# A change to a kernel

A Trainium2 kernel in raw Bass for eight cores. Each change is traced through the code before it is run; then its result is given, and at the end why.

## The inputs

From the reference program:

~~~python
kernel_name = 'mk_seq_postln_d1_jaxref_1024_9d717e'
def setup_inputs(seed: int = 0):
    np.random.seed(seed)
    _w = jnp.asarray
    def _L0_attn_setup():
        import jax, jax.numpy as jnp
        import numpy as np
        import math
        NUM_RFS = 1024
        DIM = 1024
        OUT_DIM = 1024
        B, S = (4, 2048)
        def _rfs(xw, ab, AB, gs):
            dot_products = jnp.einsum('...d,rd->...r', xw, ab[:, None] * gs)
            correction = (0.5 * jnp.sum(xw * xw, axis=-1))[..., None] * (ab * ab)
            return 1.0 / math.sqrt(NUM_RFS) * AB * jnp.exp(dot_products - correction)
        key = jax.random.key(seed)
        k1, k2, k3, k4 = jax.random.split(key, 4)
        x = jax.random.normal(k1, (B, S, DIM), dtype=jnp.float32) * 0.03
        input_weights = jax.random.normal(k2, (OUT_DIM, DIM), dtype=jnp.float32) * 0.03
        xis = jax.random.uniform(k3, (NUM_RFS,), dtype=jnp.float32) * 0.5
        proj_matrix = jax.random.normal(k4, (NUM_RFS, DIM), dtype=jnp.float32)
        return {'x': x, 'input_weights': input_weights, 'xis': xis, 'proj_matrix': proj_matrix}
    _L0_attn_in = _L0_attn_setup()
    def _L0_ffn_setup():
        import jax, jax.numpy as jnp
        import numpy as np
        DIM = 1024
        HIDDEN = 3072
        SCALE = 1.0 / 127.0
        def _dequant(w_int, dtype):
            return w_int.astype(dtype) * jnp.asarray(SCALE, dtype)
        key = jax.random.key(seed)
        k_x, k_g, k_u, k_d = jax.random.split(key, 4)
        x = jax.random.normal(k_x, (4, 2048, DIM), dtype=jnp.float32)
        w_gate = jax.random.randint(k_g, (HIDDEN, DIM), -127, 128, dtype=jnp.int32)
        w_up = jax.random.randint(k_u, (HIDDEN, DIM), -127, 128, dtype=jnp.int32)
        w_down = jax.random.randint(k_d, (DIM, HIDDEN), -127, 128, dtype=jnp.int32)
        return {'x': x, 'w_gate': w_gate, 'w_up': w_up, 'w_down': w_down}
    _L0_ffn_in = _L0_ffn_setup()
    _d = {
        "L0_attn_x": _L0_attn_in["x"],
        "L0_attn_input_weights": _L0_attn_in["input_weights"],
        "L0_attn_xis": _L0_attn_in["xis"],
        "L0_attn_proj_matrix": _L0_attn_in["proj_matrix"],
        "L0_ffn_w_gate": _L0_ffn_in["w_gate"],
        "L0_ffn_w_up": _L0_ffn_in["w_up"],
        "L0_ffn_w_down": _L0_ffn_in["w_down"],
    }
    _x0 = _d["L0_attn_x"]
    _d["L0_attn_x"] = jax.random.normal(jax.random.fold_in(jax.random.key(seed), 1), (2, 8192, 1024), dtype=_x0.dtype)
    del _x0
    return _d
~~~

## The kernel

This version passes the check below.

~~~python
import math
import numpy as np
import ml_dtypes
import concourse.bass as bass
import concourse.mybir as mybir
from concourse.bass_utils import run_bass_kernel_spmd
F32 = mybir.dt.float32
BF16 = mybir.dt.bfloat16
I8 = mybir.dt.int8
AF = mybir.ActivationFunctionType
OP = mybir.AluOpType
NCORES = 8
D = 1024
H = 3072
T = 2048
TILE = 512
NT = T // TILE
NM = T // 128
DK = D // 128
RC = D // 128
HC = H // 128
HP = HC // 2
LN32 = math.log(32.0)
KB = 1024
SLOT = 7 * 1024
A_BLOCK = {1: 4, 2: 5, 3: 0, 4: 1, 5: 6, 6: 3, 7: 2}
B_BLOCK = {1: 4, 2: 0, 3: 2, 4: 3, 5: 1, 6: 6, 7: 5}
SBUF0 = 16512
ENGINES = ("sync", "gpsimd", "vector", "scalar", "tensor")
class Prog:
    def __init__(self, nc):
        self.nc = nc
        self.q = {e: [] for e in ENGINES}
        self.sem = {}
        self.count = {}
        self.waited = {}
    def counter(self, name):
        if name not in self.sem:
            self.sem[name] = self.nc.alloc_semaphore(name)
            self.count[name] = 0
        return self.sem[name]
    def wait(self, eng, *tokens):
        for tok in tokens:
            if tok is None:
                continue
            name, val = tok
            if self.waited.get((eng, name), 0) >= val:
                continue
            self.waited[eng, name] = val
            self.q[eng].append(lambda e, h=self.sem[name], v=val: e.wait_ge(h, v))
    def run(self, eng, fn, *tokens):
        self.wait(eng, *tokens)
        self.q[eng].append(fn)
    def mark(self, eng, fn, *tokens, by=1, name=None):
        self.wait(eng, *tokens)
        name = name or "s_" + eng
        h = self.counter(name)
        self.count[name] += by
        self.q[eng].append(lambda e: fn(e).then_inc(h, by))
        return name, self.count[name]
    def dma(self, eng, name, dst, src, *tokens):
        return self.mark(eng, lambda e: e.dma_start(dst, src), *tokens, by=16, name=name)
def build_nc():
    nc = bass.Bass("TRN2", target_bir_lowering=False)
    xfm_h = nc.dram_tensor("xfm", [128, NT * 4096], F32, kind="ExternalInput")
    xtok_h = nc.dram_tensor("xtok", [T, D], F32, kind="ExternalInput")
    projT_h = nc.dram_tensor("projT", [128, 8192], F32, kind="ExternalInput")
    iwT_h = nc.dram_tensor("iwT", [128, 8192], F32, kind="ExternalInput")
    wgu_h = nc.dram_tensor("wgu", [128, HC * 2048], I8, kind="ExternalInput")
    wd_h = nc.dram_tensor("wd", [128, HC * 1024], I8, kind="ExternalInput")
    t_hbm = nc.dram_tensor("t_hbm", [128, 7, 6144], BF16, kind="Internal")
    x1_hbm = nc.dram_tensor("x1_hbm", [T, D], BF16, kind="Internal")
    xisc_h = nc.dram_tensor("xisc", [128, DK], F32, kind="ExternalInput")
    out_h = nc.dram_tensor("out", [T, D], F32, kind="ExternalOutput")
    p = Prog(nc)
    def at(name, kb, cols, dt):
        return nc.alloc_sbuf_tensor_at(name, [128, cols], dt, offset=SBUF0 + int(kb * KB))
    ident = at("ident", 0, 128, BF16)
    identsrc = at("identsrc", 0.25, 128, BF16)
    mhalf = at("mhalf", 0.5, 128, BF16)
    xisc = at("xisc_sb", 1, DK, F32)
    biasx = at("biasx", 1.0625, DK, F32)
    lnst = at("lnst", 1.125, 8 * 8, F32)
    lnst2 = at("lnst2", 1.375, 8 * 16, F32)
    proj = at("proj", 2, 8192, BF16)
    iw = at("iw", 18, 8192, BF16)
    xf = at("xf", 34, NT * 4096, BF16)
    wt = at("wt", 66, 8192, BF16)
    fe = at("fe", 82, NT * 4096, BF16)
    xtok = at("xtok_sb", 114, 4 * 1024, F32)
    sqw = at("sqw", 114, 8192, BF16)
    z1 = at("z1", 130, 3 * 1024, F32)
    sqx = at("sqx", 130, 2 * 4096, BF16)
    swbc = at("swbc", 146, 1024, F32)
    sbc = at("sbc", 150, 2 * 512, F32)
    arg = at("arg", 182, 2 * 1024, F32)
    junk = at("junk", 196, 1024, BF16)
    x1k = at("x1k", 58, 4 * 1024, BF16)
    x1t = at("x1t", 2, NT * 4096, BF16)
    xsum = at("xsum", 34, 2 * 3 * 2048, BF16)
    hact = at("hact", 58, HC * 2048, BF16)
    ring = at("ring", 154, 2 * SLOT, BF16)
    ebuf = at("ebuf", 182, 4 * 512, F32)
    wbuf = at("wbuf", 190, 4 * 512, F32)
    stage5 = at("stage5", 198, 7 * 512, BF16)
    zd = at("zd", 2, 8 * 1024, F32)
    tbuf = [at(f"tbuf{i}", kb, 6144, BF16) for i, kb in enumerate((154, 34, 178))]
    sbuf = [at(f"sbuf{i}", kb, 6144, BF16) for i, kb in enumerate((46, 166))]
    xres = at("xres", 190, 8 * 1024, BF16)
    junk2 = at("junk2", 206, 512, BF16)
    P = nc.alloc_psum_tensor("P", [128, 8 * 512], F32)
    def bank(b, n=1):
        return P[:, b * 512:(b + n) * 512]
    freed = {b: None for b in range(8)}
    t_xis = p.dma("sync", "ld_xis", xisc[:, :], xisc_h[:, :])
    t_src = p.mark("vector", lambda e: e.memset(identsrc[:, :], 1.0))
    t_half = p.mark("vector", lambda e: e.memset(mhalf[:, :], -0.5))
    t_bias = p.mark("vector", lambda e: e.tensor_scalar_add(biasx[:, :], xisc[:, :], -LN32), t_xis)
    def load(name, dst, src, *tokens):
        return p.dma("gpsimd", name, dst, src, *tokens)
    ld_x, ld_pj, ld_iw = {}, {}, {}
    def load_x(t, k):
        o = t * 4096 + k * 1024
        ld_x[t, k] = load(f"ld_x{t}{k}", xf[:, o:o + 1024], xfm_h[:, o:o + 1024])
    def load_pj(g, k):
        o = g * 4096 + k * 1024
        ld_pj[g, k] = load(f"ld_pj{g}{k}", proj[:, o:o + 1024], projT_h[:, o:o + 1024])
    for k in range(4):
        load_x(0, k)
        load_pj(0, k)
    t_ident = p.mark("gpsimd", lambda e: e.affine_select(
        ident[:, :], identsrc[:, :], [[-1, 128]], OP.is_equal, 0.0, base=0, channel_multiplier=1), t_src)
    for k in range(4):
        load_pj(1, k)
    def sums(view, toks, plan):
        out = {0: toks, 1: toks}
        for o, eng in zip((6, 4, 5, 3, 2), plan):
            one_sum(out, o, view, toks, eng)
        return out
    def one_sum(out, o, view, toks, eng):
        i, j, op = {6: (0, 2, OP.add), 4: (0, 1, OP.add), 5: (3, 1, OP.add),
                    3: (3, 0, OP.subtract), 2: (2, 1, OP.subtract)}[o]
        behind = {3: out.get(5), 2: out.get(6)}.get(o, ())
        out[o] = (p.mark(eng, lambda e: e.tensor_tensor(view(o), view(i), view(j), op), *toks, *behind),)
    def slot_block(s, i, lo=0, hi=1024):
        return ring[:, s * SLOT + i * 1024 + lo:s * SLOT + i * 1024 + hi]
    ld_stage, st_stage, stage_done = {}, {}, {}
    def stage_block(s, i, n=1):
        if s < 6:
            o = (s % 4) * 3584 + i * 512
            return ring[:, o:o + n * 512]
        return stage5[:, i * 512:(i + n) * 512]
    def stage_load(s):
        b = s % 4 if s < 6 else 4
        free = st_stage.get(s - 4 if s < 6 else s - 1 if s > 6 else None)
        ld_stage[s] = load(f"ld_stage{b}", stage_block(s, 0, 4), wd_h[:, s * 2048:(s + 1) * 2048], free)
    def stage_sums(s):
        done = sums(lambda i: stage_block(s, i), (ld_stage[s],), ["gpsimd"] * 5)
        stage_done[s] = [done[o][0] for o in (6, 4, 5, 3, 2)]
    def stage_store(s):
        b = s % 4 if s < 6 else 4
        st_stage[s] = p.dma("sync", f"st_stage{b}", t_hbm[:, :, s * 512:(s + 1) * 512],
                            stage_block(s, 0, 7).rearrange("p (k n) -> p k n", k=7), *stage_done[s])
    for t in (1, 2, 3):
        for k in range(4):
            load_x(t, k)
    for k in range(4):
        ld_iw[k] = load(f"ld_iw{k}", iw[:, k * 2048:(k + 1) * 2048], iwT_h[:, k * 2048:(k + 1) * 2048])
    for s in range(4):
        stage_load(s)
    ORDER = list(range(1, HP)) + [0]
    ld_ring, w_sum = {}, {}
    def load_ring(n, *tokens):
        s = n % 2
        ld_ring[n] = load(f"ld_ring{s}", ring[:, s * SLOT:s * SLOT + 4096],
                          wgu_h[:, ORDER[n] * 4096:(ORDER[n] + 1) * 4096], *tokens)
    def ring_sums(n, w):
        w_sum[n, w] = sums(lambda i: slot_block(n % 2, i, w * 512, w * 512 + 512), (ld_ring[n],), ["gpsimd"] * 5)
    ld_xt = {}
    z1_read = {}
    def load_xt(i):
        s = i % 4
        first = (ld_iw[3], sw_mm[0]) if i < 4 else ()
        ld_xt[i] = p.dma("sync", f"ld_xt{s}", xtok[:, s * 1024:(s + 1) * 1024],
                         xtok_h[i * 128:(i + 1) * 128, :], *first, z1_read.get(i - 4))
    s_ready, sbc_used = {}, {}
    sq_read = {}
    t_sq = {}
    def norm_x(t):
        o = (t % 2) * 4096
        for k in range(2):
            a, b = k * 2048, (k + 1) * 2048
            t_sq[t, k] = p.mark("vector", lambda e, a=a, b=b: e.tensor_tensor(
                sqx[:, o + a:o + b], xf[:, t * 4096 + a:t * 4096 + b], xf[:, t * 4096 + a:t * 4096 + b], OP.mult),
                ld_x[t, 2 * k], ld_x[t, 2 * k + 1], sq_read.get(t - 2))
    def norm_x_mm(t, b):
        o = (t % 2) * 4096
        for dk in range(DK):
            fn = lambda e, dk=dk: e.matmul(
                bank(b), mhalf[:, :], sqx[:, o + dk * 512:o + (dk + 1) * 512], start=(dk == 0), stop=(dk == DK - 1))
            if dk < DK - 1:
                p.run("tensor", fn, t_sq[t, dk // 4], t_half, freed[b])
            else:
                sq_read[t] = p.mark("tensor", fn)
        c = (t % 2) * 512
        s_ready[t] = p.mark("scalar", lambda e: e.activation(
            sbc[:, c:c + 512], bank(b), AF.Copy), sq_read[t], sbc_used.get(t - 2))
        freed[b] = s_ready[t]
    def norm_w(k):
        a, b = k * 2048, (k + 1) * 2048
        t_sq["w", k] = p.mark("vector", lambda e: e.tensor_tensor(
            sqw[:, a:b], iw[:, a:b], iw[:, a:b], OP.mult), ld_iw[k])
    unit = [0]
    arg_used = {}
    arg_n = [0]
    t_exp = {}
    def evict_exp(ps, sb, t_s, rc, width, out, t_mm):
        s = arg_n[0] % 2
        arg_n[0] += 1
        a = arg[:, s * 1024:s * 1024 + width]
        t_arg = p.mark("vector", lambda e: e.scalar_tensor_tensor(
            a, sb, xisc[:, rc:rc + 1], ps, OP.mult, OP.add), t_mm, t_s, t_xis, arg_used.get(s))
        t_out = p.mark("scalar", lambda e: e.activation(
            out, a, AF.Exp, bias=biasx[:, rc:rc + 1], scale=xisc[:, rc:rc + 1]), t_arg, t_bias)
        arg_used[s] = t_out
        return t_arg, t_out
    def feat_mm(rc, dk, t, b, g):
        lhsT = proj[:, g * 4096 + dk * 512 + (rc % 4) * 128:g * 4096 + dk * 512 + (rc % 4) * 128 + 128]
        rhs = xf[:, t * 4096 + dk * 512:t * 4096 + (dk + 1) * 512]
        fn = lambda e: e.matmul(bank(b), lhsT, rhs, start=(dk == 0), stop=(dk == DK - 1))
        w = (ld_x[t, dk // 2], ld_pj[g, dk // 2], freed[b] if dk == 0 else None)
        if dk == DK - 1:
            return p.mark("tensor", fn, *w)
        p.run("tensor", fn, *w)
        return None
    def feat_unit(t, g, mid=None):
        b0 = 4 * (unit[0] % 2)
        unit[0] += 1
        toks = {}
        for dk in range(DK):
            if dk == 6 and mid is not None:
                mid((b0 + 7) % 8)
            for j in range(4):
                toks[j] = feat_mm(4 * g + j, dk, t, b0 + j, g)
        return b0, toks
    def feat_evict(t, g, b0, toks):
        for j in range(4):
            rc = 4 * g + j
            o = (t % 2) * 512
            freed[b0 + j], t_exp[t, rc] = evict_exp(
                bank(b0 + j), sbc[:, o:o + 512], s_ready[t], rc, 512,
                fe[:, t * 4096 + rc * 512:t * 4096 + (rc + 1) * 512], toks[j])
            sbc_used[t] = freed[b0 + j]
    t_wexp = {}
    def w_mm(rc, dk, oh, b):
        lhsT = proj[:, (rc // 4) * 4096 + dk * 512 + (rc % 4) * 128:(rc // 4) * 4096 + dk * 512 + (rc % 4) * 128 + 128]
        rhs = iw[:, dk * 1024 + oh * 512:dk * 1024 + (oh + 1) * 512]
        fn = lambda e: e.matmul(bank(b), lhsT, rhs, start=(dk == 0), stop=(dk == DK - 1))
        w = (ld_iw[dk // 2], freed[b] if dk == 0 else None)
        if dk == DK - 1:
            return p.mark("tensor", fn, *w)
        p.run("tensor", fn, *w)
        return None
    def w_unit(n, mid=None):
        b0 = 4 * (unit[0] % 2)
        unit[0] += 1
        toks = {}
        for dk in range(DK):
            for j in range(2):
                for oh in range(2):
                    toks[j] = w_mm(2 * n + j, dk, oh, b0 + 2 * j + oh)
        if mid is not None:
            mid((b0 + 4) % 8 + 2)
        return b0, toks
    sw_ready = [None]
    def w_evict(n, b0, toks):
        for j in range(2):
            rc = 2 * n + j
            t_arg, t_wexp[rc] = evict_exp(bank(b0 + 2 * j, 2), swbc[:, :], sw_ready[0], rc, 1024,
                                          wt[:, rc * 1024:(rc + 1) * 1024], toks[j])
            freed[b0 + 2 * j] = freed[b0 + 2 * j + 1] = t_arg
    sw_mm = [None]
    def norm_w_mm(b):
        for dk in range(DK):
            for h in range(2):
                fn = lambda e, dk=dk, h=h: e.matmul(
                    bank(b + h), mhalf[:, :], sqw[:, dk * 1024 + h * 512:dk * 1024 + (h + 1) * 512],
                    start=(dk == 0), stop=(dk == DK - 1))
                if dk < DK - 1 or h == 0:
                    p.run("tensor", fn, t_sq["w", dk // 2], freed[b + h])
                else:
                    sw_mm[0] = p.mark("tensor", fn)
        sw_ready[0] = p.mark("scalar", lambda e: e.activation(swbc[:, :], bank(b, 2), AF.Copy), sw_mm[0])
        freed[b] = freed[b + 1] = sw_ready[0]
    norm_x(0)
    u = feat_unit(0, 0)
    norm_x_mm(0, 7)
    feat_evict(0, 0, *u)
    norm_x(1)
    u = feat_unit(0, 1)
    feat_evict(0, 1, *u)
    u = feat_unit(1, 0, mid=lambda b: norm_x_mm(1, b))
    norm_x(2)
    feat_evict(1, 0, *u)
    u = feat_unit(1, 1)
    norm_x(3)
    feat_evict(1, 1, *u)
    u = feat_unit(2, 0, mid=lambda b: norm_x_mm(2, b))
    feat_evict(2, 0, *u)
    norm_w(0)
    norm_w(1)
    u = feat_unit(2, 1)
    feat_evict(2, 1, *u)
    norm_w(2)
    norm_w(3)
    u = feat_unit(3, 0, mid=lambda b: norm_x_mm(3, b))
    feat_evict(3, 0, *u)
    for n in range(4):
        u = w_unit(n, mid=norm_w_mm if n == 0 else None)
        if n == 0:
            for i in range(4):
                load_xt(i)
        w_evict(n, *u)
    for s in range(6):
        stage_sums(s)
        stage_store(s)
        if s < 2:
            stage_load(s + 4)
    for n in (1, 0):
        load_ring(n, *[st_stage[s] for s in ((2, 3) if n == 1 else (4, 5))])
        for w in range(2):
            ring_sums(n, w)
    u = feat_unit(3, 1)
    feat_evict(3, 1, *u)
    t_mm1 = ("s_tensor", p.count["s_tensor"])
    ln_done = {}
    def ln_stats(n, z, t_z):
        c = 8 * (n % 8)
        col = lambda j: lnst[:, c + j:c + j + 1]
        t_m = p.mark("vector", lambda e: e.tensor_scalar_mul(col(1), col(0), -1.0 / D), t_z)
        t_m2 = p.mark("vector", lambda e: e.scalar_tensor_tensor(
            col(2), col(1), -1.0, col(1), OP.mult, OP.mult), t_m)
        t_v = p.mark("vector", lambda e: e.tensor_scalar_add(col(3), col(2), 1e-5), t_m2)
        t_s = p.mark("scalar", lambda e: e.activation(junk[:, :], z, AF.Square, accum_out=col(4)), t_z)
        t_l = p.mark("scalar", lambda e: e.activation(
            col(5), col(4), AF.Ln, bias=col(3), scale=1.0 / D), t_v, t_s)
        t_r = p.mark("scalar", lambda e: e.activation(col(6), col(5), AF.Exp, scale=-0.5), t_l)
        return col(1), col(6), t_r
    def attn_mm(i, oh, rc, b):
        t, m = divmod(i, 4)
        lhsT = fe[:, t * 4096 + rc * 512 + m * 128:t * 4096 + rc * 512 + (m + 1) * 128]
        rhs = wt[:, rc * 1024 + oh * 512:rc * 1024 + (oh + 1) * 512]
        fn = lambda e: e.matmul(bank(b), lhsT, rhs, start=(rc == 0), stop=(rc == RC - 1))
        w = (t_exp[t, rc], t_wexp[rc], freed[b] if rc == 0 else None)
        if rc == RC - 1 and oh == 1:
            return p.mark("tensor", fn, *w)
        p.run("tensor", fn, *w)
        return None
    ln1 = {}
    def attn(i, between=None):
        b0 = 2 * ((i + 2) % 3)
        for rc in range(RC):
            for oh in range(2):
                tok = attn_mm(i, oh, rc, b0 + oh)
        s = i % 3
        z = z1[:, s * 1024:(s + 1) * 1024]
        xt = xtok[:, (i % 4) * 1024:(i % 4 + 1) * 1024]
        c = 8 * (i % 8)
        t_z = p.mark("vector", lambda e: e.scalar_tensor_tensor(
            z, bank(b0, 2), 1.0, xt, OP.mult, OP.add, accum_out=lnst[:, c:c + 1]),
            tok, ld_xt[i], ln1.get(i - 3))
        freed[b0] = freed[b0 + 1] = t_z
        z1_read[i] = t_z
        if i + 4 < NM:
            load_xt(i + 4)
        negm, rstd, t_r = ln_stats(i, z, t_z)
        if between is not None:
            between()
        o = (i % 4) * 1024
        ln1[i] = p.mark("vector", lambda e: e.tensor_scalar(
            x1k[:, o:o + 1024], z, negm, rstd, OP.add, OP.mult), t_r, t_mm1, turned.get(i - 4), st_x1.get(i - 4))
        st_x1[i] = p.dma("sync", f"st_x1{i % 4}", x1_hbm[i * 128:(i + 1) * 128, :], x1k[:, o:o + 1024], ln1[i])
    t_x1t, turned, st_x1 = {}, {}, {}
    def turn(i, b):
        t, m = divmod(i, 4)
        pt = bank(b).bitcast(BF16)
        for dk in range(DK):
            fn = lambda e, dk=dk: e.transpose(
                pt[:, dk * 128:(dk + 1) * 128], x1k[:, (i % 4) * 1024 + dk * 128:(i % 4) * 1024 + (dk + 1) * 128], ident[:, :])
            if dk == DK - 1:
                tok = p.mark("tensor", fn)
            else:
                p.run("tensor", fn, ln1[i], t_ident, freed[b] if dk == 0 else None)
        turned[i] = tok
        dst = x1t[:, t * 4096:(t + 1) * 4096].rearrange("p (dk n) -> p dk n", dk=DK)[:, :, m * 128:(m + 1) * 128]
        src = pt.rearrange("p (dk n) -> p dk n", dk=DK)
        t_x1t[i] = freed[b] = p.mark("scalar", lambda e: e.activation(dst, src, AF.Copy), tok, t_mm1)
    x_op = {}
    def x_block(pr, i):
        if i < 4:
            row, col = ((0, 0), (1, 1), (0, 1), (1, 0))[i]
            o = (2 * pr + col) * 4096 + row * 2048
            return x1t[:, o:o + 2048]
        o = (pr * 3 + i - 4) * 2048
        return xsum[:, o:o + 2048]
    def x_sum(pr, o):
        toks = tuple(t_x1t[i] for i in range(8 * pr, 8 * pr + 8)) + (t_mm1,)
        out = x_op.setdefault(pr, {0: toks, 1: toks})
        one_sum(out, o, lambda i: x_block(pr, i), toks, "vector")
    x_todo = [5, 3, 4, 6, 2]
    def x_sum_next():
        x_sum(0, x_todo.pop(0))
    for i in range(NM):
        attn(i, x_sum_next if 10 <= i < 15 else None)
        if i >= 2:
            turn(i - 2, 6 + i % 2)
    t_h = {}
    eb_free, wb_free = {}, {}
    unit_pe = {}
    def hslot(s, half, tile):
        o = s * 4096 + half * 2048 + tile * 512
        return hact[:, o:o + 512]
    def product(k, n, pr, w, b, start, stop, *tokens):
        i, j = A_BLOCK[k], B_BLOCK[k]
        for dk in range(4):
            lhsT = slot_block(n % 2, i, w * 512 + dk * 128, w * 512 + (dk + 1) * 128)
            rhs = x_block(pr, j)[:, dk * 512:(dk + 1) * 512]
            fn = lambda e, dk=dk, lhsT=lhsT, rhs=rhs: e.matmul(
                bank(b), lhsT, rhs, start=(start and dk == 0), stop=(stop and dk == 3),
                skip_group_check=not start)
            if dk == 3:
                return p.mark("tensor", fn)
            p.run("tensor", fn, *w_sum[n, w][i], *x_op[pr][j], *tokens)
    def gate_up(u, n, pr, w):
        s = ORDER[n]
        bB, bC, bA, bZ = range(4 * w, 4 * w + 4)
        sc = 1.0 if w == 0 else 1.0 / 16129.0
        par = w * 2 + u % 2
        eb = ebuf[:, par * 512:(par + 1) * 512]
        wb = wbuf[:, par * 512:(par + 1) * 512]
        t4 = product(4, n, pr, w, bB, True, True, freed[bB])
        c4 = p.mark("scalar", lambda e: e.activation(eb, bank(bB), AF.Copy, scale=sc), t4, eb_free.get(par))
        t5 = product(5, n, pr, w, bC, True, True, freed[bC])
        e1 = p.mark("vector", lambda e: e.scalar_tensor_tensor(eb, bank(bC), -sc, eb, OP.mult, OP.add), t5, c4)
        t1 = product(1, n, pr, w, bA, True, True, freed[bA])
        e2 = p.mark("vector", lambda e: e.scalar_tensor_tensor(eb, bank(bA), sc, eb, OP.mult, OP.add), t1, e1)
        t6 = product(6, n, pr, w, bZ, True, True, freed[bZ])
        w1 = p.mark("vector", lambda e: e.scalar_tensor_tensor(
            wb, bank(bZ), sc, eb, OP.mult, OP.add), t6, e2, wb_free.get(par))
        freed[bZ] = w1
        t2 = product(2, n, pr, w, bB, False, True, c4)
        t3 = product(3, n, pr, w, bC, False, True, e1)
        t7 = product(7, n, pr, w, bA, True, True, e2)
        unit_pe[u] = t7
        h = {(i, j): hslot(s, i, 2 * pr + j) for i in range(2) for j in range(2)}
        late = (ln1[NM - 1],) + (tuple(st_x1[i] for i in range(NM - 4, NM)) + (turned[NM - 1],) if s == 0 else ())
        if w == 0:
            def silu(i, j, src, *tokens):
                return p.mark("scalar", lambda e: e.activation(h[i, j], src, AF.Silu, scale=1.0 / 127.0), *tokens)
            g21 = silu(1, 0, bank(bB), t2, *late)
            w2 = p.mark("vector", lambda e: e.scalar_tensor_tensor(wb, bank(bC), sc, wb, OP.mult, OP.add), t3, w1)
            g12 = silu(0, 1, bank(bC), t3, w2)
            w3 = p.mark("vector", lambda e: e.scalar_tensor_tensor(
                wb, bank(bB), -sc, wb, OP.mult, OP.add), t2, g21, w2)
            e3 = p.mark("vector", lambda e: e.scalar_tensor_tensor(eb, bank(bA), sc, eb, OP.mult, OP.add), t7, w1)
            wb_free[par] = silu(1, 1, wb, w3)
            eb_free[par] = silu(0, 0, eb, e3)
            freed[bB], freed[bC], freed[bA] = w3, g12, e3
            t_h[u] = eb_free[par]
            return
        sg = t_h[u]
        def mult(i, j, b, *tokens):
            return p.mark("vector", lambda e: e.scalar_tensor_tensor(
                h[i, j], bank(b), sc, h[i, j], OP.mult, OP.mult), sg, *tokens)
        h21 = mult(1, 0, bB, t2)
        w2 = p.mark("vector", lambda e: e.scalar_tensor_tensor(wb, bank(bC), sc, wb, OP.mult, OP.add), t3, w1)
        w3 = p.mark("vector", lambda e: e.scalar_tensor_tensor(wb, bank(bB), -sc, wb, OP.mult, OP.add), t2, w2)
        h12 = mult(0, 1, bC, t3)
        e3 = p.mark("vector", lambda e: e.scalar_tensor_tensor(eb, bank(bA), sc, eb, OP.mult, OP.add), t7, w1)
        wb_free[par] = p.mark("gpsimd", lambda e: e.tensor_tensor(h[1, 1], wb, h[1, 1], OP.mult), w3, sg)
        eb_free[par] = p.mark("gpsimd", lambda e: e.tensor_tensor(h[0, 0], eb, h[0, 0], OP.mult), e3, sg)
        freed[bB], freed[bC], freed[bA] = w3, h12, e3
        t_h[u] = (e3, eb_free[par])
    units = [(0, 0), (1, 0), (0, 1), (1, 1)] + [(n, pr) for n in range(2, HP) for pr in range(2)]
    for u, (n, pr) in enumerate(units):
        gate_up(u, n, pr, 0)
        if u == 0:
            turn(NM - 2, 6)
        if u == 1:
            x_sum(1, 3)
            x_sum(1, 4)
        gate_up(u, n, pr, 1)
        if u == 0:
            turn(NM - 1, 3)
            x_sum(1, 5)
        if u == 1:
            x_sum(1, 6)
            x_sum(1, 2)
        if pr == 1:
            s = {0: 6, 1: 7, 3: 8, 5: 9, 7: 10, 9: 11}.get(n)
            if n + 2 < HP:
                load_ring(n + 2, unit_pe[u])
            if s is not None:
                stage_load(s)
            if n + 2 < HP:
                for w in range(2):
                    ring_sums(n + 2, w)
            if s is not None:
                stage_sums(s)
                stage_store(s)
    SEQ = (4, 5, 1, 3, 7, 2, 6)
    last = len(units) - 1
    ld_t, t_pe = {}, {}
    def load_t(i):
        b = i % 3
        first = {0: (unit_pe[last - 2],), 1: (unit_pe[last - 1],),
                 2: (unit_pe[last], *t_h[last])}.get(i, ())
        ld_t[i] = p.dma("sync" if i < 3 else "scalar", f"ld_t{b}", tbuf[b][:, :], t_hbm[:, B_BLOCK[SEQ[i % 7]], :],
                        *first, t_pe.get(i - 3), *st_stage.values())
    ld_xr = {}
    xr_done = {}
    def xr(row, m):
        o = ((1 - row) * 4096 if row else 0) + m * 1024
        o = row * 4096 + m * 1024
        return xres[:, o:o + 1024]
    def load_xr(pr, row, m):
        i = 8 * pr + 4 * row + m
        behind = (st_stage[11],) if row else (unit_pe[last], *t_h[last])
        ld_xr[pr, row, m] = p.dma("sync", f"ld_xr{row}{m}", xr(row, m), x1_hbm[i * 128:(i + 1) * 128, :],
                                  st_x1[i], *(behind if pr == 0 else (xr_done[0, m],)))
    for m in range(4):
        load_xr(0, 1, m)
    load_t(0)
    load_t(1)
    for m in range(4):
        load_xr(0, 0, m)
    load_t(2)
    s_op = {}
    s_used = {}
    def h_block(pr, i):
        row, col = ((0, 0), (1, 1), (0, 1), (1, 0))[i]
        return hact[:, :].rearrange("p (s h t n) -> p s h t n", s=HP, h=2, t=4)[:, :, col, 2 * pr + row, :]
    def s_sum(pr, o):
        i, j, op = {6: (0, 2, OP.add), 4: (0, 1, OP.add), 5: (3, 1, OP.add),
                    3: (3, 0, OP.subtract), 2: (2, 1, OP.subtract)}[o]
        if o < 4:
            dst = h_block(pr, o)
            behind = s_op[pr, {3: 5, 2: 6}[o]]
        else:
            b = o % 2 if o != 4 else 1
            b = {6: 0, 4: 1, 5: 0}[o]
            dst = sbuf[b][:, :].rearrange("p (s n) -> p s n", s=HP)
            behind = s_used.get(b) or unit_pe[last]
        a, c = h_block(pr, i), h_block(pr, j)
        s_op[pr, o] = p.mark("vector", lambda e: e.tensor_tensor(dst, a, c, op), behind, *h_done[pr])
    h_done = {0: t_h[last - 1], 1: t_h[last]}
    def s_view(pr, o):
        if o < 4:
            return h_block(pr, o)
        return sbuf[{6: 0, 4: 1, 5: 0}[o]][:, :].rearrange("p (s n) -> p s n", s=HP)
    def zq(row, col, m):
        o = m * 2048 + row * 1024 + col * 512
        return zd[:, o:o + 512]
    st_out = {}
    part = {}
    def lcol(row, m, j):
        c = 16 * (4 * row + m) + j
        return lnst2[:, c:c + 1]
    junk_used = [None]
    def square_half(row, col, m, tok):
        junk_used[0] = p.mark("scalar", lambda e: e.activation(
            junk2[:, :], zq(row, col, m), AF.Square, accum_out=lcol(row, m, 2 + col)), tok, junk_used[0])
        return junk_used[0]
    def norm_out(pr, row, m, t_a, t_early, early, late):
        col = lambda j: lcol(row, m, j)
        t_e = p.mark("vector", lambda e: e.tensor_scalar(
            col(4), col(2 + early), 1.0 / D, 1e-5, OP.mult, OP.add), t_early)
        t_q = square_half(row, late, m, t_a)
        t_m = p.mark("vector", lambda e: e.tensor_scalar(col(5), col(0), col(1), 1.0 / D, OP.add, OP.mult), t_a)
        t_n = p.mark("vector", lambda e: e.tensor_scalar(col(6), col(0), col(1), -1.0 / D, OP.add, OP.mult), t_a)
        t_v = p.mark("vector", lambda e: e.scalar_tensor_tensor(
            col(7), col(6), col(5), col(4), OP.mult, OP.add), t_n, t_e)
        t_l = p.mark("scalar", lambda e: e.activation(
            col(8), col(2 + late), AF.Ln, bias=col(7), scale=1.0 / D), t_v, t_q)
        t_r = p.mark("scalar", lambda e: e.activation(col(9), col(8), AF.Exp, scale=-0.5), t_l)
        z = zd[:, m * 2048 + row * 1024:m * 2048 + (row + 1) * 1024]
        t_o = p.mark("vector", lambda e: e.tensor_scalar(z, z, col(6), col(9), OP.add, OP.mult), t_r)
        i = 8 * pr + 4 * row + m
        st_out[pr, row, m] = p.dma("sync", f"st{row}{m}", out_h[i * 128:(i + 1) * 128, :], z, t_o)
    def add(out, b, sc, other, acc, *tokens):
        if acc is None:
            return p.mark("vector", lambda e: e.scalar_tensor_tensor(
                out, bank(b), sc, other, OP.mult, OP.add), *tokens)
        return p.mark("vector", lambda e: e.scalar_tensor_tensor(
            out, bank(b), sc, other, OP.mult, OP.add, accum_out=acc), *tokens)
    def pool(out, a, c, op, *tokens):
        return p.mark("gpsimd", lambda e: e.tensor_tensor(out, a, c, op), *tokens)
    zt = {}
    def down_evict(pr, k, m, b, tok):
        z11, z12, z21, z22 = zq(0, 0, m), zq(0, 1, m), zq(1, 0, m), zq(1, 1, m)
        x0, x1 = xr(0, m), xr(1, m)
        if k == 4:
            zt[m] = {21: add(z21, b, 1.0, x1[:, 0:512], None, tok, ld_xr[pr, 1, m], st_out.get((pr - 1, 1, m)))}
            freed[b] = zt[m][21]
            return
        q = zt[m]
        if k == 5:
            q[12] = add(z12, b, 1.0, x0[:, 512:1024], None, tok, ld_xr[pr, 0, m], st_out.get((pr - 1, 0, m)))
            q[11] = add(z11, b, -1.0, z21, None, q[21])
            freed[b] = q[11]
        elif k == 1:
            q[11] = freed[b] = add(z11, b, 1.0, z11, None, tok, q[11])
        elif k == 3:
            q[12] = freed[b] = add(z12, b, 1.0, z12, lcol(0, m, 1), tok, q[12])
            q["q12"] = square_half(0, 1, m, q[12])
            q[22] = pool(z22, z11, z12, OP.add, q[11], q[12])
            t = pool(z11, z11, x0[:, 0:512], OP.add, q[22])
            q[11] = pool(z11, z11, x1[:, 0:512], OP.subtract, t)
            t = pool(z22, z22, x0[:, 512:1024], OP.subtract, q[22])
            q[22] = xr_done[pr, m] = pool(z22, z22, x1[:, 512:1024], OP.add, t)
        elif k == 7:
            q[11] = freed[b] = add(z11, b, 1.0, z11, lcol(0, m, 0), tok, q[11])
            norm_out(pr, 0, m, q[11], q["q12"], 1, 0)
        elif k == 2:
            q[21] = freed[b] = add(z21, b, 1.0, z21, lcol(1, m, 0), tok, q[21])
            q["q21"] = square_half(1, 0, m, q[21])
            q[22] = pool(z22, z22, z21, OP.subtract, q[22], q[21])
        else:
            q[22] = freed[b] = add(z22, b, 1.0, z22, lcol(1, m, 1), tok, q[22])
            norm_out(pr, 1, m, q[22], q["q21"], 0, 1)
    def down(i):
        pr, k = i // 7, SEQ[i % 7]
        o = A_BLOCK[k]
        ready = s_op[pr, o] if o > 1 else None
        view = s_view(pr, o)
        t_b = tbuf[i % 3]
        for m in range(4):
            b = (4 * i + m) % 8
            for s in range(HP):
                lhsT = view[:, s, m * 128:(m + 1) * 128]
                rhs = t_b[:, s * 512:(s + 1) * 512]
                fn = lambda e, lhsT=lhsT, rhs=rhs, s=s, b=b: e.matmul(
                    bank(b), lhsT, rhs, start=(s == 0), stop=(s == HP - 1))
                if s == HP - 1:
                    tok = p.mark("tensor", fn)
                elif s == 0:
                    p.run("tensor", fn, ld_t[i], ready, *h_done[pr], freed[b])
                else:
                    p.run("tensor", fn)
            down_evict(pr, k, m, b, tok)
        t_pe[i] = tok
        if o in (6, 4, 5):
            s_used[{6: 0, 4: 1, 5: 0}[o]] = tok
        if i + 3 < 14:
            load_t(i + 3)
    s_sum(0, 6)
    for i in range(14):
        pr, k = i // 7, SEQ[i % 7]
        down(i)
        if k == 4:
            s_sum(pr, 4)
        elif k == 5:
            s_sum(pr, 2)
        elif k == 1:
            s_sum(pr, 5)
        elif k == 3:
            s_sum(pr, 3)
        elif k == 2 and pr == 0:
            s_sum(1, 6)
            for m in range(4):
                load_xr(1, 1, m)
                load_xr(1, 0, m)
    p.wait("sync", *st_out.values())
    with nc.Block() as block:
        @block.sync
        def _(e):
            for f in p.q["sync"]:
                f(e)
        @block.gpsimd
        def _(e):
            for f in p.q["gpsimd"]:
                f(e)
        @block.vector
        def _(e):
            for f in p.q["vector"]:
                f(e)
        @block.scalar
        def _(e):
            for f in p.q["scalar"]:
                f(e)
        @block.tensor
        def _(e):
            for f in p.q["tensor"]:
                f(e)
    return nc
_NC_CACHE = None
def _get_nc():
    global _NC_CACHE
    if _NC_CACHE is None:
        _NC_CACHE = build_nc()
    return _NC_CACHE
def kernel(L0_attn_x, L0_attn_input_weights, L0_attn_xis, L0_attn_proj_matrix,
           L0_ffn_w_gate, L0_ffn_w_up, L0_ffn_w_down):
    x = np.asarray(L0_attn_x, dtype=np.float32)
    iw = np.asarray(L0_attn_input_weights, dtype=np.float32)
    xis = np.asarray(L0_attn_xis, dtype=np.float32)
    proj = np.asarray(L0_attn_proj_matrix, dtype=np.float32)
    wg = np.asarray(L0_ffn_w_gate, dtype=np.int32)
    wu = np.asarray(L0_ffn_w_up, dtype=np.int32)
    wd = np.asarray(L0_ffn_w_down, dtype=np.int32)
    def pack(mT, nchunk):
        f = mT.shape[1]
        return np.ascontiguousarray(
            mT.reshape(nchunk, 128, f).transpose(1, 0, 2).reshape(128, nchunk * f))
    xr = x.reshape(16384, D)
    xfmT = xr.T
    projT = np.ascontiguousarray(
        proj.T.reshape(DK, 128, 2, 512).transpose(1, 2, 0, 3).reshape(128, 8192))
    iwT = pack(np.ascontiguousarray(iw.T), DK)
    quads = ((0, 0), (1, 1), (0, 1), (1, 0))
    gu = np.stack([wg.astype(np.int8), wu.astype(np.int8)]).reshape(2, 2, HP, 128, 2, 4, 128)
    gu = np.stack([gu[:, i, :, :, j] for i, j in quads])
    wgu = np.ascontiguousarray(gu.transpose(5, 2, 0, 1, 4, 3).reshape(128, HC * 2048))
    wdq = wd.T.astype(np.int8).reshape(2, HP, 128, 2, 512)
    wdq = np.stack([wdq[i, :, :, j] for i, j in quads])
    wdT = np.ascontiguousarray(wdq.transpose(2, 1, 0, 3).reshape(128, HC * 1024))
    xisc = np.ascontiguousarray(xis.reshape(DK, 128).T)
    in_maps = []
    for c in range(NCORES):
        xfc = xfmT[:, c * T:(c + 1) * T].reshape(DK, 128, NT, TILE)
        xfc = np.ascontiguousarray(
            xfc.transpose(1, 2, 0, 3).reshape(128, NT * 4096))
        in_maps.append(dict(
            xfm=xfc, xtok=np.ascontiguousarray(xr[c * T:(c + 1) * T]),
            projT=projT, iwT=iwT, wgu=wgu, wd=wdT, xisc=xisc))
    nc = _get_nc()
    res = run_bass_kernel_spmd(nc, in_maps, core_ids=list(range(NCORES)))
    out = np.concatenate([res.results[c]["out"] for c in range(NCORES)], axis=0)
    return out.reshape(2, 8192, D)
~~~

## The check

Each version is built for the chip and then run in the instruction-level simulator with its race detector on. The run must end, and the outputs must be finite and agree with the reference within bounds. A version can fail by a data race, a semaphore race, a deadlock, NaN or inf, wrong values, a read of memory that it has not written, or a refusal by the build. The simulator fills memory that was never written with NaN and refuses most reads of bytes that still belong to an earlier tile.

## Change 1, to the kernel above

~~~diff
--- before.py
+++ after.py
@@ -94,15 +94,16 @@
     swbc = at("swbc", 146, 1024, F32)
     sbc = at("sbc", 150, 2 * 512, F32)
     arg = at("arg", 182, 2 * 1024, F32)
-    junk = at("junk", 196, 1024, BF16)
+    junk = at("junk", 205, 1024, BF16)
     x1k = at("x1k", 58, 4 * 1024, BF16)
     x1t = at("x1t", 2, NT * 4096, BF16)
     xsum = at("xsum", 34, 2 * 3 * 2048, BF16)
     hact = at("hact", 58, HC * 2048, BF16)
+    zh = at("zh", 58, HC * 1024, F32)
     ring = at("ring", 154, 2 * SLOT, BF16)
     ebuf = at("ebuf", 182, 4 * 512, F32)
     wbuf = at("wbuf", 190, 4 * 512, F32)
-    stage5 = at("stage5", 198, 7 * 512, BF16)
+    stage = [at(f"stage{i}", kb, 7 * 512, BF16) for i, kb in enumerate((198, 190))]
     zd = at("zd", 2, 8 * 1024, F32)
     tbuf = [at(f"tbuf{i}", kb, 6144, BF16) for i, kb in enumerate((154, 34, 178))]
     sbuf = [at(f"sbuf{i}", kb, 6144, BF16) for i, kb in enumerate((46, 166))]
@@ -145,28 +146,26 @@
     def slot_block(s, i, lo=0, hi=1024):
         return ring[:, s * SLOT + i * 1024 + lo:s * SLOT + i * 1024 + hi]
     ld_stage, st_stage, stage_done = {}, {}, {}
-    def stage_block(s, i, n=1):
-        if s < 6:
-            o = (s % 4) * 3584 + i * 512
-            return ring[:, o:o + n * 512]
-        return stage5[:, i * 512:(i + n) * 512]
+    def stage_buf(s):
+        return s % 2 if s < 4 else 0
     def stage_load(s):
-        b = s % 4 if s < 6 else 4
-        free = st_stage.get(s - 4 if s < 6 else s - 1 if s > 6 else None)
-        ld_stage[s] = load(f"ld_stage{b}", stage_block(s, 0, 4), wd_h[:, s * 2048:(s + 1) * 2048], free)
+        b = stage_buf(s)
+        free = st_stage.get(s - 2 if s < 5 else s - 1)
+        ld_stage[s] = load(f"ld_stage{b}", stage[b][:, 0:2048], wd_h[:, s * 2048:(s + 1) * 2048], free)
     def stage_sums(s):
-        done = sums(lambda i: stage_block(s, i), (ld_stage[s],), ["gpsimd"] * 5)
+        b = stage[stage_buf(s)]
+        done = sums(lambda i: b[:, i * 512:(i + 1) * 512], (ld_stage[s],), ["gpsimd"] * 5)
         stage_done[s] = [done[o][0] for o in (6, 4, 5, 3, 2)]
     def stage_store(s):
-        b = s % 4 if s < 6 else 4
-        st_stage[s] = p.dma("sync", f"st_stage{b}", t_hbm[:, :, s * 512:(s + 1) * 512],
-                            stage_block(s, 0, 7).rearrange("p (k n) -> p k n", k=7), *stage_done[s])
+        b = stage_buf(s)
+        st_stage[s] = p.dma("gpsimd" if s < 4 else "sync", f"st_stage{s if s < 4 else 4}", t_hbm[:, :, s * 512:(s + 1) * 512],
+                            stage[b][:, :].rearrange("p (k n) -> p k n", k=7), *stage_done[s])
     for t in (1, 2, 3):
         for k in range(4):
             load_x(t, k)
     for k in range(4):
         ld_iw[k] = load(f"ld_iw{k}", iw[:, k * 2048:(k + 1) * 2048], iwT_h[:, k * 2048:(k + 1) * 2048])
-    for s in range(4):
+    for s in range(2):
         stage_load(s)
     ORDER = list(range(1, HP)) + [0]
     ld_ring, w_sum = {}, {}
@@ -176,6 +175,8 @@
                           wgu_h[:, ORDER[n] * 4096:(ORDER[n] + 1) * 4096], *tokens)
     def ring_sums(n, w):
         w_sum[n, w] = sums(lambda i: slot_block(n % 2, i, w * 512, w * 512 + 512), (ld_ring[n],), ["gpsimd"] * 5)
+    for n in range(2):
+        load_ring(n)
     ld_xt = {}
     z1_read = {}
     def load_xt(i):
@@ -321,15 +322,16 @@
             for i in range(4):
                 load_xt(i)
         w_evict(n, *u)
-    for s in range(6):
+    for s in range(2):
         stage_sums(s)
         stage_store(s)
-        if s < 2:
-            stage_load(s + 4)
-    for n in (1, 0):
-        load_ring(n, *[st_stage[s] for s in ((2, 3) if n == 1 else (4, 5))])
+    for n in range(2):
         for w in range(2):
             ring_sums(n, w)
+        stage_load(n + 2)
+    for s in range(2, 4):
+        stage_sums(s)
+        stage_store(s)
     u = feat_unit(3, 1)
     feat_evict(3, 1, *u)
     t_mm1 = ("s_tensor", p.count["s_tensor"])
@@ -446,7 +448,7 @@
         e2 = p.mark("vector", lambda e: e.scalar_tensor_tensor(eb, bank(bA), sc, eb, OP.mult, OP.add), t1, e1)
         t6 = product(6, n, pr, w, bZ, True, True, freed[bZ])
         w1 = p.mark("vector", lambda e: e.scalar_tensor_tensor(
-            wb, bank(bZ), sc, eb, OP.mult, OP.add), t6, e2, wb_free.get(par))
+            wb, bank(bZ), sc, eb, OP.mult, OP.add), t6, e2, wb_free.get(par), st_stage[3])
         freed[bZ] = w1
         t2 = product(2, n, pr, w, bB, False, True, c4)
         t3 = product(3, n, pr, w, bC, False, True, e1)
@@ -497,17 +499,17 @@
             x_sum(1, 6)
             x_sum(1, 2)
         if pr == 1:
-            s = {0: 6, 1: 7, 3: 8, 5: 9, 7: 10, 9: 11}.get(n)
+            s = n + 2 if 2 <= n < 10 else None
             if n + 2 < HP:
                 load_ring(n + 2, unit_pe[u])
             if s is not None:
-                stage_load(s)
+                stage_sums(s)
+                stage_store(s)
             if n + 2 < HP:
                 for w in range(2):
                     ring_sums(n + 2, w)
-            if s is not None:
-                stage_sums(s)
-                stage_store(s)
+            if 1 <= n < 9:
+                stage_load(n + 3)
     SEQ = (4, 5, 1, 3, 7, 2, 6)
     last = len(units) - 1
     ld_t, t_pe = {}, {}
@@ -515,7 +517,7 @@
         b = i % 3
         first = {0: (unit_pe[last - 2],), 1: (unit_pe[last - 1],),
                  2: (unit_pe[last], *t_h[last])}.get(i, ())
-        ld_t[i] = p.dma("sync" if i < 3 else "scalar", f"ld_t{b}", tbuf[b][:, :], t_hbm[:, B_BLOCK[SEQ[i % 7]], :],
+        ld_t[i] = p.dma("sync", f"ld_t{b}", tbuf[b][:, :], t_hbm[:, B_BLOCK[SEQ[i % 7]], :],
                         *first, t_pe.get(i - 3), *st_stage.values())
     ld_xr = {}
     xr_done = {}
@@ -558,24 +560,32 @@
         if o < 4:
             return h_block(pr, o)
         return sbuf[{6: 0, 4: 1, 5: 0}[o]][:, :].rearrange("p (s n) -> p s n", s=HP)
-    def zq(row, col, m):
-        o = m * 2048 + row * 1024 + col * 512
-        return zd[:, o:o + 512]
+    def zrow(pr, row, m):
+        if pr == 0:
+            o = m * 2048 + row * 1024
+            return zd[:, o:o + 1024].rearrange("p (c n) -> p c n", c=2)
+        seg = zh[:, :].rearrange("p (s g n) -> p s g n", s=HP, g=4)
+        if row == 0:
+            return seg[:, 4 + 2 * m:6 + 2 * m, 2, :]
+        o = m * 2048 + 1024
+        return zh[:, o:o + 2 * 1024 - 512].rearrange("p (c n) -> p c n", c=3)[:, 0:3:2, :]
+    def zq(pr, row, col, m):
+        return zrow(pr, row, m)[:, col, :]
     st_out = {}
     part = {}
     def lcol(row, m, j):
         c = 16 * (4 * row + m) + j
         return lnst2[:, c:c + 1]
     junk_used = [None]
-    def square_half(row, col, m, tok):
+    def square_half(pr, row, col, m, tok):
         junk_used[0] = p.mark("scalar", lambda e: e.activation(
-            junk2[:, :], zq(row, col, m), AF.Square, accum_out=lcol(row, m, 2 + col)), tok, junk_used[0])
+            junk2[:, :], zq(pr, row, col, m), AF.Square, accum_out=lcol(row, m, 2 + col)), tok, junk_used[0])
         return junk_used[0]
-    def norm_out(pr, row, m, t_a, t_early, early, late):
+    def norm_out(pr, row, m, t_a, t_early, early, late, *read):
         col = lambda j: lcol(row, m, j)
         t_e = p.mark("vector", lambda e: e.tensor_scalar(
             col(4), col(2 + early), 1.0 / D, 1e-5, OP.mult, OP.add), t_early)
-        t_q = square_half(row, late, m, t_a)
+        t_q = square_half(pr, row, late, m, t_a)
         t_m = p.mark("vector", lambda e: e.tensor_scalar(col(5), col(0), col(1), 1.0 / D, OP.add, OP.mult), t_a)
         t_n = p.mark("vector", lambda e: e.tensor_scalar(col(6), col(0), col(1), -1.0 / D, OP.add, OP.mult), t_a)
         t_v = p.mark("vector", lambda e: e.scalar_tensor_tensor(
@@ -583,10 +593,10 @@
         t_l = p.mark("scalar", lambda e: e.activation(
             col(8), col(2 + late), AF.Ln, bias=col(7), scale=1.0 / D), t_v, t_q)
         t_r = p.mark("scalar", lambda e: e.activation(col(9), col(8), AF.Exp, scale=-0.5), t_l)
-        z = zd[:, m * 2048 + row * 1024:m * 2048 + (row + 1) * 1024]
-        t_o = p.mark("vector", lambda e: e.tensor_scalar(z, z, col(6), col(9), OP.add, OP.mult), t_r)
+        z = zrow(pr, row, m)
+        t_o = p.mark("vector", lambda e: e.tensor_scalar(z, z, col(6), col(9), OP.add, OP.mult), t_r, *read)
         i = 8 * pr + 4 * row + m
-        st_out[pr, row, m] = p.dma("sync", f"st{row}{m}", out_h[i * 128:(i + 1) * 128, :], z, t_o)
+        st_out[pr, row, m] = p.dma("sync", f"st{row}{m}", out_h[i * 128:(i + 1) * 128, :].rearrange("p (c n) -> p c n", c=2), z, t_o)
     def add(out, b, sc, other, acc, *tokens):
         if acc is None:
             return p.mark("vector", lambda e: e.scalar_tensor_tensor(
@@ -597,33 +607,35 @@
         return p.mark("gpsimd", lambda e: e.tensor_tensor(out, a, c, op), *tokens)
     zt = {}
     def down_evict(pr, k, m, b, tok):
-        z11, z12, z21, z22 = zq(0, 0, m), zq(0, 1, m), zq(1, 0, m), zq(1, 1, m)
+        z11, z12, z21, z22 = [zq(pr, i, j, m) for i in range(2) for j in range(2)]
         x0, x1 = xr(0, m), xr(1, m)
         if k == 4:
-            zt[m] = {21: add(z21, b, 1.0, x1[:, 0:512], None, tok, ld_xr[pr, 1, m], st_out.get((pr - 1, 1, m)))}
+            left = (t_pe[4], s_op[0, 5]) if pr else ()
+            zt[m] = {21: add(z21, b, 1.0, x1[:, 0:512], None, tok, ld_xr[pr, 1, m], *left)}
             freed[b] = zt[m][21]
             return
         q = zt[m]
         if k == 5:
-            q[12] = add(z12, b, 1.0, x0[:, 512:1024], None, tok, ld_xr[pr, 0, m], st_out.get((pr - 1, 0, m)))
+            q[12] = add(z12, b, 1.0, x0[:, 512:1024], None, tok, ld_xr[pr, 0, m])
             q[11] = add(z11, b, -1.0, z21, None, q[21])
             freed[b] = q[11]
+            q[22] = pool(z22, x1[:, 512:1024], x0[:, 512:1024], OP.subtract, ld_xr[pr, 0, m], ld_xr[pr, 1, m],
+                         t_pe[6] if pr else None)
         elif k == 1:
             q[11] = freed[b] = add(z11, b, 1.0, z11, None, tok, q[11])
+            q[22] = pool(z22, z22, z11, OP.add, q[22], q[11])
+            t = pool(z11, z11, x0[:, 0:512], OP.add, q[22])
+            q[11] = xr_done[pr, m] = pool(z11, z11, x1[:, 0:512], OP.subtract, t)
         elif k == 3:
             q[12] = freed[b] = add(z12, b, 1.0, z12, lcol(0, m, 1), tok, q[12])
-            q["q12"] = square_half(0, 1, m, q[12])
-            q[22] = pool(z22, z11, z12, OP.add, q[11], q[12])
-            t = pool(z11, z11, x0[:, 0:512], OP.add, q[22])
-            q[11] = pool(z11, z11, x1[:, 0:512], OP.subtract, t)
-            t = pool(z22, z22, x0[:, 512:1024], OP.subtract, q[22])
-            q[22] = xr_done[pr, m] = pool(z22, z22, x1[:, 512:1024], OP.add, t)
+            q["q12"] = square_half(pr, 0, 1, m, q[12])
+            q[22] = pool(z22, z22, z12, OP.add, q[22], q[12])
         elif k == 7:
             q[11] = freed[b] = add(z11, b, 1.0, z11, lcol(0, m, 0), tok, q[11])
-            norm_out(pr, 0, m, q[11], q["q12"], 1, 0)
+            norm_out(pr, 0, m, q[11], q["q12"], 1, 0, q[22])
         elif k == 2:
             q[21] = freed[b] = add(z21, b, 1.0, z21, lcol(1, m, 0), tok, q[21])
-            q["q21"] = square_half(1, 0, m, q[21])
+            q["q21"] = square_half(pr, 1, 0, m, q[21])
             q[22] = pool(z22, z22, z21, OP.subtract, q[22], q[21])
         else:
             q[22] = freed[b] = add(z22, b, 1.0, z22, lcol(1, m, 1), tok, q[22])
@@ -647,12 +659,13 @@
                     p.run("tensor", fn, ld_t[i], ready, *h_done[pr], freed[b])
                 else:
                     p.run("tensor", fn)
+            if m == 3:
+                t_pe[i] = tok
+                if i + 3 < 14:
+                    load_t(i + 3)
             down_evict(pr, k, m, b, tok)
-        t_pe[i] = tok
         if o in (6, 4, 5):
             s_used[{6: 0, 4: 1, 5: 0}[o]] = tok
-        if i + 3 < 14:
-            load_t(i + 3)
     s_sum(0, 6)
     for i in range(14):
         pr, k = i // 7, SEQ[i % 7]
@@ -665,11 +678,12 @@
             s_sum(pr, 5)
         elif k == 3:
             s_sum(pr, 3)
+            if pr == 0:
+                for m in range(4):
+                    load_xr(1, 1, m)
+                    load_xr(1, 0, m)
         elif k == 2 and pr == 0:
             s_sum(1, 6)
-            for m in range(4):
-                load_xr(1, 1, m)
-                load_xr(1, 0, m)
     p.wait("sync", *st_out.values())
     with nc.Block() as block:
         @block.sync
~~~

### Trace

1. Hunks in order.
- `junk` moves 196→205 KiB; new `zh` (fp32, 58–154 KiB, over `hact`); `stage5` becomes `stage[0]` (198–205) and `stage[1]` (190–197).
- Stage helpers: buffer s%2 for s<4, else 0; stores 0–3 on gpsimd, semaphores `st_stage0..3`; stores 4–11 on sync, `st_stage4`.
- Early `stage_load` for 0, 1 only; `load_ring(0)`, `load_ring(1)` early, no tokens.
- Sums and stores 0–3 before the last `feat_unit`.
- `w1` also waits `st_stage[3]`.
- FFN loop: load n+3, sums and store n+2.
- All `load_t` on sync.
- `zrow`/`zq`: pr=1 results in `zh`; `norm_out` gains `*read`; 3-D `z` and store.
- `down_evict`: both `st_out.get((pr - 1, ...))` waits removed; `left` and `t_pe[6]` added; z22 chain reordered; `xr_done` at k=1.
- `t_pe[i]`, `load_t(i+3)` before the m=3 eviction.
- `load_xr(1, ...)` after k=3.

2. Space. `junk` ends at 16512 + 207·1024 = 228480 bytes, below 229376 (224 KiB), level with `junk2`. `zh` is 24·1024·4 = 96 KiB, equal to `hact`. `junk` overlaps `xr(1,3)` (204–206). That load waits `st_stage[11]`, behind gpsimd's waits on `unit_pe`, behind products that wait `t_x1t[15]`, a scalar count past the last Square. Ordered.

3. Stages. `free`: s=0,1 none; s=2→store 0; s=3→store 1; s=4→store 2; s=5→store 4; s=11→store 10. Each is the previous user of the same buffer, and each store waits all five sums. Loop: n=1 loads 4; n=2 sums and stores 4, loads 5; n=8 stores 10, loads 11; n=9 stores 11. All twelve slices of `t_hbm` are written. Are two DMAs ever in flight on `ld_stage0` or `st_stage4`? Load s waits the full count of the prior store, and store s follows load s, so never. `stage[1]` lies in `wbuf`; the first `wb` write carries `st_stage[3]`. `arg` ends at 190, clear of it. The gpsimd stores are plain bf16 copies.

4. Early ring loads. `ring` (154–182) lies between `sbc` (ends 154) and `arg` (starts 182), and the stages no longer use it, so the dropped tokens guarded nothing that remains. `ring_sums` waits `ld_ring[n]`.

5. Layout of `zh`. Per s, `hact` holds 8 KiB; segment g is 2 KiB. g=0 is h0,t0–1 (pr=0 blocks 0 and 3), g=2 is h1,t0–1 (pr=0 blocks 2 and 1); g=1 and 3 belong to pr=1. Row 0: s=4+2m, 5+2m at g=2, so s=4..11. Row 1: offsets m·2048+1024 (s=m, g=2) and m·2048+2048 (s=m+1, g=0); m=3 gives s=3,g=2 and s=4,g=0. The sixteen segments are distinct and none touches pr=1 bytes. Later-dim steps are 2048 and 1024 elements, inside the row.

6. Are the pr=0 blocks dead when `zh` is written? With `SEQ` and `A_BLOCK`, i=0..6 read blocks 1, 6, 4, 0, 2, 5, 3. At g=2 the last readers are `down(4)` and `s_sum(0, 5)`; `left = (t_pe[4], s_op[0, 5])` sits on the vector queue before z21, hence before z12 and z11. At g=0 the last reader is `down(6)`, whose `ready` is `s_op[0, 3]`; the pool write of z22 waits `t_pe[6]`. Every segment is written under `zh` (k=4, k=5) before a read. For pr=0, z22 lands in `zd` over `x1t`, behind `ld_xr[0, 0, m]`, which waits `unit_pe[last]`.

7. Values. Before: z22 = z11(k=1) + z12(k=3) − x0b + x1b − z21 + M6, with a and b the column halves. After: x1b − x0b at k=5, + z11 at k=1, + z12 at k=3, − z21 at k=2, + M6. Same sum. z11 still gains x0a − x1a after the pool has read it (`t` waits `q[22]`). The in-place norm of row 0 overwrites z12, which the k=3 pool reads; `q[22]` passed as `*read` holds it back. All pool operands are SBUF.

8. `xres` reload. Its pr=0 readers are at k=4, 5, 1. `xr_done[0, m]` is the last pool op, behind `q[11]` (a vector count past the k=4 and k=5 adds) and the k=5 pool op. The first waits at 16 on `ld_xr` precede it, so the second increments are ordered.

9. Sync queue, for cycles: `load_t(3..6)`, `load_xr(1, ...)`, three row-0 stores, `load_t(7)`, the fourth store, and so on. Each waits on work of step i or earlier, which needs only loads already queued. `t_pe.get(i - 3)` is set on the line before `load_t`. No cycle forms.

10. Removed waits, statistics side. `lnst2` columns are reused by pr=1. pr=0's `t_o` waits `t_r`, which follows `t_l` and `t_v`. pr=1's `t_n` waits `t_a`, a later vector count than that `t_o`; scalar writes wait later vector tokens. These stay ordered without `st_out`. `zd` is not rewritten by pr=1.

11. Removed waits, semaphore side. The store is `p.dma("sync", f"st{row}{m}", ...)`; the name has no pr. `st00` gets +16 from store (0,0,0) at i=4, token 16, and +16 from store (1,0,0) at i=11, token 32. Previously the vector engine waited `st00 >= 16` at k=5 of pr=1, upstream of the second store. Does anything else wait on it now? The only remaining use is `p.wait("sync", *st_out.values())`. The dict yields the pr=0 tokens first, `waited` holds nothing for these names, so sync emits `wait_ge(st00, 16)` and later `wait_ge(st00, 32)`, both after the two DMAs are issued. Does a `ld_t` completion in between imply the first store finished? The Trainium skill, DMA: Bandwidth & Descriptors, states that only the full completion count says a DMA's data has landed, and that two DMAs in flight on one semaphore can fill each other's count. The code has no wait on that count. If nothing else shows the first store finished, the wait at 16 can be met by increments of either store; the same would hold for all eight `st{row}{m}`. The later wait at 32 keeps the data safe, but in that case the two increments are unordered against the wait at 16.

12. Weighing. Space, stage reuse, the `zh` aliasing, arithmetic and queue order all close on quoted lines; the tightest data access is the z22 write over block 3, closed by `t_pe[6]`. The one open fault is the shared `st{row}{m}` semaphore, present in the program on every schedule, met at the pr=1 stores and the final waits. The forecast is a semaphore race; a pass remains possible if the detector tolerates it because of the following wait at 32.

Verdict before the run: it fails with a semaphore race (chance of passing: 27 in 100).

### Result

The version passed the check. It also gave the right result on a Trainium2 chip.

## Why change 1 passed

A near version failed with a data race:

~~~text
RaceCondition: Single-core race (core 0)
WRITE(zd_73) without proper synchronization with prior op READ(zd_73) which is Pool instruction #306, but this WRITE is only synchronized with Pool instructions through #296.
Prior Instruction I-792 :  PL TensorTensor out=[dt.float32@zd_73_set+1536:[[8192, 128], [1, 512]]] in=[dt.float32@zd_73_set+1536:[[8192, 128], [1, 512]], dt.float32@zd_73_set+512:[[8192, 128], [1, 512]]] op=AluOpType.add  update:S[s_gpsimd]++1
[cut]
~~~

From that version to this one:

~~~diff
--- before.py
+++ after.py
@@ -582,5 +582,5 @@
             junk2[:, :], zq(pr, row, col, m), AF.Square, accum_out=lcol(row, m, 2 + col)), tok, junk_used[0])
         return junk_used[0]
-    def norm_out(pr, row, m, t_a, t_early, early, late):
+    def norm_out(pr, row, m, t_a, t_early, early, late, *read):
         col = lambda j: lcol(row, m, j)
         t_e = p.mark("vector", lambda e: e.tensor_scalar(
@@ -595,5 +595,5 @@
         t_r = p.mark("scalar", lambda e: e.activation(col(9), col(8), AF.Exp, scale=-0.5), t_l)
         z = zrow(pr, row, m)
-        t_o = p.mark("vector", lambda e: e.tensor_scalar(z, z, col(6), col(9), OP.add, OP.mult), t_r)
+        t_o = p.mark("vector", lambda e: e.tensor_scalar(z, z, col(6), col(9), OP.add, OP.mult), t_r, *read)
         i = 8 * pr + 4 * row + m
         st_out[pr, row, m] = p.dma("sync", f"st{row}{m}", out_h[i * 128:(i + 1) * 128, :].rearrange("p (c n) -> p c n", c=2), z, t_o)
@@ -633,5 +633,5 @@
         elif k == 7:
             q[11] = freed[b] = add(z11, b, 1.0, z11, lcol(0, m, 0), tok, q[11])
-            norm_out(pr, 0, m, q[11], q["q12"], 1, 0)
+            norm_out(pr, 0, m, q[11], q["q12"], 1, 0, q[22])
         elif k == 2:
             q[21] = freed[b] = add(z21, b, 1.0, z21, lcol(1, m, 0), tok, q[21])
~~~

The place most open to breaking is `z12`. At k=3 gpsimd reads it in `q[22] = pool(z22, z22, z12, OP.add, q[22], q[12])`, and at k=7 the vector engine rewrites the whole of row 0 in place in `t_o`.

In the passing kernel the k=3 read of `z12` was followed by the pool ops ending in `q[11]`, and the k=7 `add` waited on that token, which covered the read. The change moves that `q[11]` chain to k=1, ahead of the read, so a new wait is needed. `norm_out(pr, 0, m, q[11], q["q12"], 1, 0, q[22])` passes the reader's token through `*read` to `t_o` (hunks 1 to 3).

The near version lacks it. I-792 writes `zd_73_set+1536` and reads `+1536` and `+512`. For pr=0, m=0 these are z22 (1024 + 512) and z12, so I-792 is the k=3 add. The writer is cut from the message, but the three hunks change only the waits of `t_o`, so it is `t_o`. It was synchronized only through Pool #296, while the read is #306.

The rule comes from the message and from the Trainium skill, Trainium Architecture — The Big Picture: engines are ordered only by semaphores, so an overwrite must wait on the other engine's last read.

The shared `st{row}{m}` semaphores do no harm to the data. Each ends in a wait at 32, the full count of both stores.

The trace in hindsight. Step 12 went wrong when it ranked this a fault "on every schedule" and forecast a semaphore race. It was assumed without checking that no `ld_t` completion in between implies the first store finished.

`p.wait("sync", *st_out.values())` emits eight waits at 16, then eight at 32, with no instruction between or after them. Even an early pass would release only another wait, and 32 needs both stores. The two stores read different buffers (`zd`, `zh`) and write different rows of `out_h`. The warning in the Trainium skill, DMA: Bandwidth & Descriptors, concerns using data after a mixed count, and nothing here does that. Step 11 noted that 32 "keeps the data safe". No message shows how the detector treats this pair.

In the passing kernel the removed `st_out.get((pr - 1, ...))` waits ordered the stores.

Step 7 found the deciding wait, but step 12 named the z22 write as tightest.

To carry over. When accumulation steps are moved between stages, list each buffer's last reader on another engine and check that the later in-place write still waits on a token at or after that read. Before calling two DMAs on one semaphore a fault, check whether the later DMA's increments are ordered after the partial-count wait or after the increments that it counted; they race only when they are ordered after neither.
